# A change to a kernel

A Trainium2 kernel in raw Bass. Each change is traced through the code before it is run; then its result is given, and at the end why.

## The inputs

From the reference program:

~~~python
kernel_name = 'mk_xattn_ffn_d2_seqx_r8_4cdc60'
~~~

The reference program's inputs, by name, type and shape:

~~~text
x: float32 [2, 512, 128]
ctx_1024: float32 [2, 77, 128]
mask_Bx1x1xS2_if1: int32 [2, 1, 1, 77]
L0_xattn_Wq: float32 [128, 128]
L0_xattn_bq: float32 [128]
L0_xattn_Wk: float32 [128, 128]
L0_xattn_bk: float32 [128]
L0_xattn_Wv: float32 [128, 128]
L0_xattn_bv: float32 [128]
L0_xattn_Wo: float32 [128, 128]
L0_xattn_bo: float32 [128]
L0_ffn_rW1: float32 [64, 128]
L0_ffn_rb1: float32 [64]
L0_ffn_ln_g: float32 [64]
L0_ffn_ln_b: float32 [64]
L0_ffn_rW2: float32 [8, 64]
L0_ffn_rb2: float32 [8]
L0_ffn_qW: float32 [8, 128, 128]
L0_ffn_qb: float32 [8, 128]
L0_ffn_kW: float32 [8, 128, 128]
L0_ffn_kb: float32 [8, 128]
L0_ffn_vW: float32 [8, 128, 128]
L0_ffn_vb: float32 [8, 128]
L0_ffn_oW: float32 [8, 128, 128]
L0_ffn_ob: float32 [8, 128]
L1_xattn_W: float32 [128, 128]
L1_xattn_b: float32 [128]
L1_ffn_Wqkv: float32 [6, 128, 3072]
L1_ffn_q_scale: float32 [6, 64]
L1_ffn_k_scale: float32 [6, 64]
L1_ffn_Wo: float32 [6, 1024, 128]
L1_ffn_ln_g: float32 [6, 128]
L1_ffn_ln_b: float32 [6, 128]
L1_ffn_W1: float32 [6, 128, 682]
L1_ffn_b1: float32 [6, 682]
L1_ffn_W2: float32 [6, 341, 128]
L1_ffn_b2: float32 [6, 128]
~~~

## The kernel

This version passes the check below. Parts that the changes do not touch are left out, as marked.

~~~python
from contextlib import ExitStack
import concourse.bass as bass
from concourse import mybir
F32 = mybir.dt.float32
BF16 = mybir.dt.bfloat16
I32 = mybir.dt.int32
ALU = mybir.AluOpType
ACT = mybir.ActivationFunctionType
AX = mybir.AxisListType
B, S, E, SC = 2, 512, 128, 77
NT = B * S // 128
TB = S // 128
H, DH = 16, 8
HG = 4
NE, RH = 8, 64
DEPTH, HL, DL, W = 6, 16, 64, 32
INNER = HL * DL
HP = HL // 2
FI = 341
FC = ((0, 128), (128, 128), (256, 85))
# ... lines 21 to 39 left out
        self.PM = self.ps("PM", [128, 2, 512])
# ... lines 41 to 45 left out
    def sb(self, name, shape, dt=F32):
        return self.ctx.enter_context(self.nc.sbuf_tensor(name, shape, dt))
# ... lines 48 to 51 left out
class Chain:
    def __init__(self, eng, sem):
        self.eng, self.sem, self.n = eng, sem, 0
    def add(self, ins):
        self.n += 1
        ins.then_inc(self.sem, 1)
    def wait(self):
        self.eng.wait_ge(self.sem, self.n)
# ... lines 60 to 62 left out
class Event:
    def __init__(self, sem, per, credit=0):
        self.sem, self.per, self.credit = sem, per, credit
    def at(self, layer, idx):
        return layer * self.per + (idx + 1 + self.credit)
class Norm:
# ... lines 69 to 71 left out
    def vector(self, dve, chain):
# ... lines 73 to 79 left out
        v.tensor_scalar(m.STD[:, :], m.MV[:, :, 1], LN_EPS, None, ALU.add).then_inc(self.var, 1)
        dve.wait_ge(self.std, 1)
        chain.link(v.reciprocal(m.RSTD[:, :], m.STD[:, :]))
        for n in range(NT):
            v.tensor_scalar(self.dst[:, n, :], self.src[:, n, :], m.MV[:, n, 0:1], m.RSTD[:, n:n + 1],
                            ALU.subtract, ALU.mult).then_inc(self.xn, 1)
    def scalar(self, act):
# ... lines 87 to 89 left out
        for b in range(B if self.transposed else 0):
            act.wait_ge(self.t, b + 1)
            s.activation(m.XNT[:, b * S:(b + 1) * S], m.PM[:, b, :], ACT.Copy).then_inc(self.done, 1)
# ... lines 93 to 104 left out
def stage_a(nc, shared, d):
    with ExitStack() as ctx:
        m = shared.within(ctx)
        X, XNT, CTX, CTXT, PA, PM, PV, PX = m.X, m.XNT, m.CTX, m.CTXT, m.PA, m.PM, m.PV, m.PX
        WQ, WK, WV = (m.sb(n, [128, HG * 128]) for n in ("WQ", "WK", "WV"))
        WO = m.sb("WO", [128, HG, E])
# ... lines 111 to 131 left out
        with nc.Block() as block:
# ... lines 133 to 204 left out
            def _(act):
# ... lines 206 to 225 left out
                for n in range(NT):
                    act.wait_ge(shifted, n + 1)
                    nc.scalar.activation(P[:, n % 2], P[:, n % 2], ACT.Exp, scale=SCALE).then_inc(exped, 1)
                    for q in range(4):
# ... lines 230 to 233 left out
                        nc.scalar.activation(PT[:, 4 * q:4 * q + 4, :], PM[0:SC, k % 2, :].rearrange("k (j q) -> k j q", j=4),
                                             ACT.Copy).then_inc(turned_out, 1)
# ... lines 236 to 238 left out
                    nc.scalar.activation(OT[:, :, :], PV[:, :].rearrange("p (g q) -> p g q", g=HG), ACT.Copy).then_inc(mixed_out, 1)
            @block.vector
            def _(dve):
# ... lines 242 to 248 left out
                v.tensor_tensor(BO[:, :], BO[:, :], PV[:, 0:E], ALU.add).then_inc(added, 1)
                def shift(n):
# ... lines 251 to 254 left out
                    v.tensor_tensor(p.rearrange("p (g j) k -> p g j k", j=4), PA[:, :, 0:4 * SC].rearrange("p g (j k) -> p g j k", j=4),
                                    bc(bc(MASK[:, b, :], 1, [128, 4, SC]), 1, [128, HG, 4, SC]), ALU.add).then_inc(read, 1)
# ... lines 257 to 259 left out
                def weigh(n):
# ... lines 261 to 264 left out
                    v.tensor_tensor(p, p, bc(REC[:, :], 2, [128, H, SC]), ALU.mult).then_inc(weighted, 1)
                shift(0)
                dve.wait_ge(bv_rep, 1)
                for n in range(NT + 1):
                    if n < NT:
                        weigh(n)
                    if n:
                        dve.wait_ge(projected, n)
                        chain.link(v.tensor_tensor(X[:, n - 1, :], X[:, n - 1, :], PX[:, 0:E], ALU.add))
                        v.tensor_tensor(X[:, n - 1, :], X[:, n - 1, :], BO[:, :], ALU.add).then_inc(added, 1)
                    if n + 1 < NT:
                        shift(n + 1)
def stage_b_router(nc, shared, d, GATE):
    with ExitStack() as ctx:
        m = shared.within(ctx)
        X, XNT, PA, PM, PV, PX = m.X, m.XNT, m.PA, m.PM, m.PV, m.PX
        W1, W2, OW = m.sb("RW1", [128, RH]), m.sb("RW2", [RH, NE]), m.sb("ROW", [128, NE * E])
# ... lines 282 to 292 left out
        with nc.Block() as block:
# ... lines 294 to 330 left out
            def _(act):
# ... lines 332 to 336 left out
                s.activation(HT[:, :].rearrange("p (b q) -> p b q", b=B), PM[0:RH, :, :], ACT.Copy).then_inc(q["turned_out"], 1)
# ... lines 338 to 340 left out
                s.activation(GT[:, :].rearrange("p (b q) -> p b q", b=B), PM[0:NE, :, :], ACT.Copy).then_inc(q["gturned_out"], 1)
            @block.vector
            def _(dve):
# ... lines 344 to 357 left out
                v.tensor_scalar(m.STD[:, :], m.MV[:, :, 1], LN_EPS, None, ALU.add).then_inc(q["var"], 1)
# ... lines 359 to 387 left out
                v.tensor_tensor(GATE[:, :, :], EXP[:, :, :], bc(REC[:, :], 2, log), ALU.mult).then_inc(q["gated"], 1)
                dve.wait_ge(q["const"], 1)
                v.tensor_tensor(C[:, :], OB[:, :], PV[0:NE, 0:E], ALU.add).then_inc(q["cready"], 1)
                dve.wait_ge(q["base"], 1)
                v.tensor_tensor(X[:, :, :], X[:, :, :], PA[:, 1:3, :].rearrange("p b (t e) -> p (b t) e", t=TB), ALU.add).then_inc(q["added"], 1)
# ... lines 393 to 396 left out
KQ = TERMS * DH
# ... lines 398 to 414 left out
EARLY = ("q", "k", "v", "rows")
USES = sum(len(slot_uses(False, False, g)) for g in range(NG))
def use(e, g, what):
    first = isinstance(e, int) and e == 0
    last = isinstance(e, int) and e == NE - 1
    before = len(EARLY) if first else len(EARLY) - 3 + e * USES
# ... lines 421 to 423 left out
def stage_b_experts(nc, shared, d, GATE):
    with ExitStack() as ctx:
        m = shared.within(ctx)
        X, XNT, PA, PM, PV, PX = m.X, m.XNT, m.PA, m.PM, m.PV, m.PX
        QW, KW = m.sb("EQW", [128, E]), m.sb("EKW", [128, E])
        QB, KB = m.sb("EQB", [128, 1]), m.sb("EKB", [128, 1])
        VW, OW = m.sb("EVW", [128, 128]), m.sb("EOW", [128, E])
# ... lines 431 to 447 left out
        filled, drained = m.sem("e_filled"), m.sem("e_drained")
# ... lines 449 to 457 left out
        with nc.Block() as block:
            @block.sync
            def _(sp):
# ... lines 461 to 465 left out
                def take_out(e, b):
                    k = e * B + b
                    for i in range(2):
                        sp.wait_ge(parted, k * 2 + (i + 1))
                        for part, (at, n) in enumerate(RUNS):
                            for r in range(2):
                                x = PARTS[64 * r:64 * r + 64, i]
                                src = x[:, part:part + 1, :].broadcast_to([64, n, S]) if i == 0 else x[:, 0:n, :]
                                sp.dma_start(park[b, i, r, at:at + n].rearrange("t x n -> x t n"), src).then_inc(parked, 16)
# ... lines 475 to 480 left out
                def slot(e, g, first, last):
                    uses = [w for _, w in slot_uses(first, last, g)]
# ... lines 483 to 490 left out
                    if g == 2 and not last:
                        sp.wait_ge(filled, use(e, 1, "v"))
                        load(VW, "vWT", e + 1, v_in)
                    if g == 1 and not first:
                        sp.wait_ge(filled, use(e, 0, "o"))
# ... lines 496 to 510 left out
            def _(pool):
                gp = nc.gpsimd
                def split(e, b, first_use):
                    for i in range(2):
                        k = (e * B + b) * 2 + i
                        pool.wait_ge(drained, first_use + i)
                        if not (isinstance(k, int) and k < 2):
                            pool.wait_ge(parked, (e * B + b) * PARK)
                        pool.sem_inc(pool_passed, 1)
# ... lines 520 to 524 left out
                        pool.sem_inc(pool_passed, 1)
# ... lines 526 to 528 left out
                def split_maxima(e, g):
                    k, x = e * NG + g, NM[:, g % 2]
                    pool.wait_ge(maxed, k * 16 + 16)
                    pool.sem_inc(pool_passed, 1)
# ... lines 533 to 536 left out
                    pool.sem_inc(pool_passed, 1)
# ... lines 538 to 540 left out
                def slot(e, g, first, last):
                    uses = [w for _, w in slot_uses(first, last, g)]
# ... lines 543 to 560 left out
            def _(pe):
                def scratch(n):
                    if not (isinstance(n, int) and n == 1):
                        pe.wait_ge(drained, n - 1)
                def proj(e, b, what, n):
# ... lines 566 to 569 left out
                    pe.matmul(PX[:, :], lhsT=w[:, 0:E], rhs=XNT[:, b * S:(b + 1) * S], start=True, stop=True).then_inc(filled, 1)
                def values(e, b, n):
# ... lines 572 to 577 left out
                    mm.then_inc(filled, 1)
                def turn4(src, n):
# ... lines 580 to 583 left out
                    mm.then_inc(filled, 1)
# ... lines 585 to 587 left out
                def out_proj(e, n, b):
# ... lines 589 to 594 left out
                    mm.then_inc(filled, 1)
# ... lines 596 to 683 left out
            def _(act):
# ... lines 685 to 692 left out
                def proj_out(e, b, what, n):
                    k = (e * B + b) * 2
                    act.wait_ge(filled, n)
                    if not (isinstance(k, int) and k == 0):
                        act.wait_ge(parted, k)
                    i, bias = (0, QB) if what == "q" else (1, KB)
                    s_.activation(Q32[:, i, :], PX[:, :], ACT.Identity, bias=bias[:, :]).then_inc(drained, 1)
                def values_out(b, n):
                    act.wait_ge(filled, n)
                    s_.activation(VP[:, b, :, :, 0:DH], PX[:, :].rearrange("p (t h d) -> p t h d", t=TB, h=H), ACT.Copy).then_inc(drained, 1)
                def rows_out(e, g, n):
                    k = e * NG + g
                    act.wait_ge(filled, n)
                    if not (isinstance(k, int) and k < 2):
                        act.wait_ge(rows_in, (k - 1) * 64)
                    s_.activation(ROWS[:, g % 2, :], PX[0:12, :], ACT.Copy).then_inc(drained, 1)
                def rows_sent(g, n):
                    act.wait_ge(drained, n)
                    for j in range(4):
                        at = 64 * (j % 2) + KQ
                        act.dma_start(QX[at:at + 3, g // HG, 2 * (g % HG) + j // 2, :], ROWS[3 * j:3 * j + 3, g % 2, :]).then_inc(rows_in, 16)
                def mix_out(k, g):
                    act.wait_ge(mixed, 4 * k + 4)
                    s_.activation(AVS[:, g % 2, :], PV[:, :], ACT.Copy).then_inc(mixed_out, 1)
                def ont_out(n):
                    act.wait_ge(filled, n)
                    s_.activation(ONT[:, :], PX[:, :], ACT.Copy).then_inc(drained, 1)
# ... lines 720 to 752 left out
            def _(dve):
                v = nc.vector
                def maxima(e, g, s):
                    t, pair = s // 2, 1 - s % 2
                    for r in range(2):
                        j = 2 * pair + r
                        dve.wait_ge(qscored, (e * NG + g) * 16 + (2 * s + r + 1))
                        v.tensor_reduce(NM[:, g % 2, t, j, 0:1], PM[:, r, :], AX.X, ALU.max, negate=True).then_inc(maxed, 1)
                def normalise(e, g, n, k):
                    b, hg = g // HG, g % HG
                    dve.wait_ge(filled, n)
# ... lines 764 to 767 left out
                    v.tensor_tensor(RSG[:, :, :], RS[:, :, :], bc(GC[:, b * TB:(b + 1) * TB], 2, [128, TB, 4]), ALU.mult).then_inc(normed, 1)
                    dve.wait_ge(normed, 2 * k + 2)
                    v.tensor_tensor(ON[:, b, :, hg * 32:(hg + 1) * 32].rearrange("p t (j d) -> p t j d", j=4), av[:, :, :, 0:DH],
                                    bc(RSG[:, :, :], 3, [128, TB, 4, DH]), ALU.mult).then_inc(drained, 1)
                def add_out(b, n):
                    dve.wait_ge(filled, n)
                    x = X[:, b * TB:(b + 1) * TB, :]
                    v.tensor_tensor(x, x, PX[:, :].rearrange("p (t e) -> p t e", t=TB), ALU.add).then_inc(drained, 1)
                def slot(e, g, first, last):
                    gp, ep = (g - 1) % NG, e - int(g == 0)
                    (e1, g1), (e2, g2) = (ahead(e, g, i) for i in (1, 2))
                    uses = [w for _, w in slot_uses(first, last, g)]
# ... lines 780 to 803 left out
def stage_c(nc, shared, d, V):
    with ExitStack() as ctx:
        m = shared.within(ctx)
        X, XNT, CTX, CTXT, PA, PM, PX = m.X, m.XNT, m.CTX, m.CTXT, m.PA, m.PM, m.PX
# ... lines 808 to 813 left out
        with nc.Block() as block:
# ... lines 815 to 847 left out
            def _(act):
# ... lines 849 to 853 left out
                s.activation(PT[:, :].rearrange("p (b q) -> p b q", b=B), PM[0:SC, :, :], ACT.Copy).then_inc(q["turned_out"], 1)
                act.wait_ge(q["mixed"], 1)
                s.activation(CO[:, :].rearrange("p (b q) -> p b q", b=B), PA[:, 2:4, :], ACT.Copy).then_inc(q["mixed_out"], 1)
            @block.vector
            def _(dve):
# ... lines 859 to 869 left out
                v.tensor_tensor(P[:, :, :], P[:, :, :], bc(REC[:, :], 2, wide), ALU.mult).then_inc(q["weighted"], 1)
# ... lines 871 to 875 left out
def layer_order():
    forward = {(0, 0): [("f1a", None)], (0, 1): [("f1b", None)], (1, 0): [("f2", None)],
               (1, 1): [("f3", 0)], (1, 2): [("f3", 1), ("f3", 2)], (1, 3): [("f4", None)]}
    order = []
    for k in range(NT + 5):
        s, o = k - 2, k - 3
        if k == PERIOD:
            order.append((k, -5, "early", None))
        if 0 <= s < NT:
            order.append((k, 0, "score", s))
        if 1 <= k <= NT:
            order.append((k, 5, "vin", k - 1))
        if k in (0, TB):
            order.append((k, 1, "shift", k // TB))
        for c in range(4):
            at = 10 * (c + 1)
            if k <= NT:
                order.append((k, at, "proj", (k, c)))
            if c == 0 and 0 <= o < NT:
                order.append((k, at + -1, "pturn", o))
            if c == 1 and 0 <= s < NT:
                order.append((k, at + 1, "exp", s))
            if c == 2 and 0 <= s < NT:
                order.append((k, at + 3, "weigh", s))
            if c in (1, 2) and 0 <= o < NT:
                order.append((k, at + 4, ("mix", "oturn")[c - 1], o))
            if c == 3 and 0 <= o < NT:
                order.append((k, at + 5, "out", o))
            for b in range(B):
                for name, x in forward.get((k - TB * (b + 1) - 3, c), []):
                    order.append((k, at + (1 if name in ("f1a", "f2") else 6), name, b if x is None else 3 * b + x))
        if k < NT:
            order.append((k, 48, "vout", k))
        if k == NT + 2:
            order.append((k, 49, "output", None))
        if k == NT + 4:
            order.append((k, 49, "late", None))
    return order
FIRST = [(0, name, n) for k, at, name, n in layer_order() if k < PERIOD]
LAST = [(1, name, n) for k, at, name, n in layer_order() if k >= PERIOD]
BODY = [(k // PERIOD, name, n) for k, at, name, n in sorted(layer_order(), key=lambda x: (x[0] % PERIOD, x[1], -x[0]))]
class Bank:
    def __init__(self, filled, drained, uses):
        self.filled, self.drained = filled, drained
        self.first, self.body, self.last = ([(back, u) for back, name, n in order for u in uses(name, n)] for order in (FIRST, BODY, LAST))
    def number(self, layer, use_):
        back = int((1, use_) in self.body)
        body = layer + back
        if isinstance(body, int) and body == 0:
            return self.first.index((back, use_)) + 1
        before = (body - 1) * len(self.body) + len(self.first)
# ... lines 927 to 932 stand in the diff
        X, Y, PA, PM, PV, PX = m.X, m.Y, m.PA, m.PM, m.PV, m.PX
        WQKV, WO = m.sb("DWQKV", [128, 3 * INNER]), m.sb("DWO", [128, HP, E])
        W1, W2 = m.sb("DW1", [128, 2 * FI]), m.sb("DW2", [128, 3, E])
        COLS = m.sb("DCOLS", [128, 8])
        B2 = m.sb("DB2", [128, E])
        SCL, ROT = m.sb("DSCL", [128, 4, DL]), m.sb("DROT", [128, 4, TB, DL])
        TAB = m.sb("DTAB", [128, 4, TB, DL])
        MASK = m.sb("DMASK", [128, 2, DL])
# ... lines 941 to 947 stand in the diff
        KT = m.sb("DKT", [128, B, HP, W + S])
        P = m.sb("DP", [128, 2, HL, DL])
        MAX, SUM, REC = (m.sb(n, [128, 2, HL]) for n in ("DMAX", "DSUM", "DREC"))
        VT = m.sb("DVT", [128, 2, 2, 512])
        vpark = nc.dram_tensor("d_vpark", (B, W + S, 2, HP * DL), F32, kind="Internal").ap()
        PT, OT = m.sb("DPT", [128, HP, 128]), m.sb("DOT", [128, HP, 128])
        XL, XLT = m.XN[:, 0:TB, :], m.XN[:, TB:NT, :].rearrange("p t e -> p (t e)")
        GE, U = m.XNT[:, :].rearrange("p (i n) -> p i n", i=2), m.sb("DU", [128, 3, S])
        norm = Norm(m, "d_norm", X, Y, transposed=False)
        step, padded, const = m.sem("d_step"), m.sem("d_padded"), m.sem("d_const")
        w_in, s_in = m.sem("d_w_in"), m.sem("d_s_in")
        o_in, r_in = m.sem("d_o_in"), m.sem("d_r_in")
        finished, stored = m.sem("d_finished"), m.sem("d_stored")
        sp_passed, zeroed, vparked, vloaded = m.sem("d_sp_passed"), m.sem("d_zeroed"), m.sem("d_vparked"), m.sem("d_vloaded")
        pe_passed, pool_passed, dve_passed = m.sem("d_pe_passed"), m.sem("d_pool_passed"), m.sem("d_dve_passed")
        def ev(name, per, credit=0):
            return Event(m.sem("d_" + name), per, credit)
        tables = ev("tables", 1)
# ... lines 966 to 973 stand in the diff
        joined, rooted = ev("joined", 2 * NT), ev("rooted", 4 * NT)
        roped = ev("roped", 4 * NT, 2)
        turned, turned_out = ev("turned", 4 * NT, 4), ev("turned_out", 4 * NT, 1)
        banded = m.sem("d_banded")
        scored, masked, maxed = ev("scored", NT), ev("masked", NT, 1), ev("maxed", NT)
        shifted, exped, wsum, wrec = (ev(x, NT) for x in ("shifted", "exped", "wsum", "wrec"))
        pturned, pturned_out, mixed, weighted = (ev(x, 2 * NT) for x in ("pturned", "pturned_out", "mixed", "weighted"))
        oturned, ot_out = ev("oturned", 2 * NT, 4), ev("ot_out", 2 * NT, 2)
        added = ev("added", NT)
        xs = bank("xs", lambda name, n: [(name, n)] if name in ("shift", "f1a") else [])
# ... lines 984 to 986 left out
        with nc.Block() as block:
            @block.sync
            def _(sp):
                def early(i):
                    sp.dma_start(WQKV[:, :], d["WqkvR"][i].rearrange("o p n -> (o p) n")).then_inc(w_in, 16)
                    sp.dma_start(SCL[:, :, :], d["scales"][i].broadcast_to([128, 4, DL])).then_inc(s_in, 16)
                flat = lambda x: x.rearrange("o p n -> (o p) n")
                def output(i):
                    sp.dma_start(WO[:, :, :].rearrange("p h e -> p (h e)"), flat(d["WoR"][i])).then_inc(o_in, 16)
                def late(i):
                    for dst, src in ((W1[:, :], flat(d["W1"][i])), (W2[:, :, :].rearrange("p c e -> p (c e)"), flat(d["W2R"][i])),
                                     (COLS[:, :], flat(d["cols"][i])), (B2[:, :], d["b2R"][i].broadcast_to([128, E]))):
                        sp.dma_start(dst, src).then_inc(r_in, 16)
                sp.dma_start(ROT[:, :, :, :], d["rot"]).then_inc(const, 16)
# ... lines 1001 to 1008 stand in the diff
                    sp.dma_start(vpark[b, W + t * 128:W + (t + 1) * 128, :, :].rearrange("p r e -> p (r e)"),
                                 VT[:, n % 2, :, :].rearrange("p r e -> p (r e)")).then_inc(vparked, 16)
                def vin(layer, n):
                    b, t = divmod(n, TB)
                    sp.wait_ge(vparked, 16 * (layer * NT + n + 1))
                    sp.sem_inc(sp_passed, 1)
                    if not (isinstance(layer, int) and layer == 0 and n < 3):
                        sp.wait_ge(mixed.sem, mixed.at(layer, 2 * (n - 3 if n >= 3 else (-2, -1, -3)[n]) + 1))
                        sp.sem_inc(sp_passed, 1)
                    for par in range(2):
                        for half in range(2):
                            at = t * 128 + W * half
                            dst = V[64 * par + W * half:64 * par + W * half + W, n % 3, :, par, :, :].rearrange("p w h e -> p w (h e)")
                            src = vpark[b, at:at + 4 * W, par, :].rearrange("(w j) e -> j w e", j=W)
                            sp.dma_start(dst, src).then_inc(vloaded, 16)
                def piece(layer, name, n, nxt):
                    if name == "vout":
                        vout(layer, n)
# ... lines 1027 to 1033 stand in the diff
                        early(nxt)
                    elif name == "output" and nxt is not None:
                        sp.wait_ge(pv.filled, pv.number(layer, ("out", NT - 1)))
                        sp.sem_inc(sp_passed, 1)
                        output(nxt)
                    elif name == "late" and nxt is not None:
                        sp.wait_ge(y_done.sem, y_done.at(layer, B - 1))
                        sp.sem_inc(sp_passed, 1)
# ... lines 1042 to 1046 left out
                for b in range(B):
                    sp.dma_start(vpark[b, 0:W, :, :].rearrange("j r (q e) -> (j r q) e", e=HP * W),
                                 KT[:, b, :, 0:W]).then_inc(zeroed, 16)
                sp.wait_ge(zeroed, 32)
                for back, name, n in FIRST:
                    piece(0, name, n, None)
                with sp.Fori(1, DEPTH) as layer:
                    nxt = bass.ds(layer, 1)
                    for back, name, n in BODY:
                        piece(layer - back, name, n, nxt)
                for back, name, n in LAST:
                    piece(DEPTH - back, name, n, None)
# ... lines 1059 to 1062 left out
            def _(pool):
                g = nc.gpsimd
                g.memset(HALF[:, :], -0.5).then_inc(padded, 1)
                g.memset(XS[:, :, :], 0.0).then_inc(padded, 1)
                g.memset(KT[:, :, :, 0:W], 0.0).then_inc(padded, 1)
                pool.wait_ge(padded, 3)
                pool.wait_ge(const, 32)
                pool.sem_inc(roped.sem, roped.credit)
                def piece(layer, name, n):
                    if name == "shift" and n == 0:
                        pool.wait_ge(s_in, layer * 16 + 16)
                        pool.wait_ge(rotated.sem, rotated.at(layer, -1))
                        pool.sem_inc(pool_passed, 1)
                        for i in range(4):
                            ins = g.tensor_tensor(TAB[:, i, :, :], ROT[:, i, :, :], bc(SCL[:, i, :], 1, [128, TB, DL]), ALU.mult)
                        ins.then_inc(tables.sem, 1)
                    elif name == "proj" and n[0] < NT:
# ... lines 1080 to 1083 left out
                        pool.wait_ge(rotated.sem, rotated.at(layer, k))
                        pool.wait_ge(turned.sem, turned.at(layer, k - 4))
                        queries = n[1] < 2
                        g.tensor_tensor(qr, r1, r2, ALU.add).then_inc(roped.sem if queries else joined.sem, 1)
                        pool.wait_ge(floored.sem, floored.at(layer, k))
                        g.tensor_tensor(rn, rn, HALF[:, 0:8], ALU.pow).then_inc(rooted.sem, 1)
                        if not queries:
                            pool.wait_ge(joined.sem, joined.at(layer, 2 * n[0] + n[1] - 2))
                            pool.wait_ge(rooted.sem, rooted.at(layer, k))
                            g.tensor_tensor(qr.rearrange("p (h e) -> p h e", h=8), qr.rearrange("p (h e) -> p h e", h=8),
                                            bc(rn, 2, [128, 8, DL]), ALU.mult).then_inc(roped.sem, 1)
                    elif name == "f1b":
                        pool.wait_ge(lifted.sem, lifted.at(layer, n))
                        g.tensor_tensor(m.RSTD[:, 0:TB], m.STD[:, 0:TB], HALF[:, 0:TB], ALU.pow).then_inc(fstd.sem, 1)
                for back, name, n in FIRST:
                    piece(0, name, n)
                with pool.Fori(1, DEPTH) as layer:
                    for back, name, n in BODY:
                        piece(layer - back, name, n)
                for back, name, n in LAST:
                    piece(DEPTH - back, name, n)
            @block.tensor
            def _(pe):
                for e in (turned, oturned):
                    pe.sem_inc(e.sem, e.credit)
                pe.wait_ge(padded, 3)
                def piece(layer, name, n):
                    def wait(e, idx):
                        pe.wait_ge(e.sem, e.at(layer, idx))
                    def free(bank_, use_):
# ... lines 1114 to 1119 stand in the diff
                        k = 4 * n + c
                        if n < NT:
                            if t == 0 and c == 0:
# ... lines 1123 to 1131 stand in the diff
                            for i in range(4):
# ... lines 1133 to 1142 stand in the diff
                            pe.wait_ge(banded, 2)
                        wait(turned_out, 4 * n + 3)
                        wait(masked, n - 1)
                        pe.sem_inc(pe_passed, 1)
                        for par in range(2):
                            pe.matmul(PA[:, par, :], lhsT=EYE[:, :], rhs=bc(BAND[:, int(t > 0), :], 1, [128, HP, DL]),
                                      start=True, stop=False, skip_group_check=True)
                        for hp in range(HP):
                            for w in range(4):
                                for par in range(2):
                                    r = slice(64 * par, 64 * par + 64)
                                    mm = pe.matmul(PA[32 * w:32 * w + 32, par, hp * DL:(hp + 1) * DL],
                                                   lhsT=QT[r, n % 2, hp, w * W:(w + 1) * W],
                                                   rhs=KT[r, b, hp, t * 128 + w * W:t * 128 + (w + 2) * W], start=False, stop=True,
# ... lines 1157 to 1167 left out
                    def mix(n):
                        wait(pturned_out, 2 * n + 1)
                        pe.wait_ge(vloaded, 64 * (layer * NT + n + 1))
                        pe.sem_inc(pe_passed, 1)
                        for hp in range(HP):
                            for w in range(4):
                                mm = pe.matmul(PA[32 * w:32 * w + 32, 2 + hp // 4, hp % 4 * 128:(hp % 4 + 1) * 128], lhsT=PT[:, hp, w * W:(w + 1) * W],
# ... lines 1175 to 1185 left out
                    def out_proj(n):
# ... lines 1187 to 1189 left out
                        free(pv, ("out", n))
                        for hp in range(HP):
                            mm = pe.matmul(PV[:, 0:E], lhsT=OT[:, hp, :], rhs=WO[:, hp, :], start=hp == 0, stop=hp == HP - 1)
                        mm.then_inc(pv.filled, 1)
                    def turn_batch(what, b, src):
                        free(pv, (what, b))
                        for t in range(TB):
                            mm = turn(m, pe, PV[:, t * 128:(t + 1) * 128], src(t))
                        mm.then_inc(pv.filled, 1)
# ... lines 1199 to 1201 left out
                    elif name == "proj":
                        proj(*n)
# ... lines 1204 to 1216 left out
                    elif name == "f1b":
                        pe.wait_ge(xs.drained, xs.number(layer, ("f1a", n)))
                        turn_batch(name, n, lambda t: XS[:, n, W + t * 128:W + (t + 1) * 128])
                    elif name == "f2":
                        wait(xl_made, n)
                        turn_batch(name, n, lambda t: XL[:, t, :])
                    elif name == "f3":
                        c = n % 3
                        at, k = FC[c]
# ... lines 1226 to 1237 stand in the diff
                                mm = pe.matmul(PV[:, t * 128:(t + 1) * 128], lhsT=U[0:k, c, t * 128:(t + 1) * 128], rhs=W2[0:k, c, :],
                                               start=c == 0, stop=c == 2)
                        mm.then_inc(pv.filled, 1)
                for back, name, n in FIRST:
                    piece(0, name, n)
                with pe.Fori(1, DEPTH) as layer:
                    for back, name, n in BODY:
                        piece(layer - back, name, n)
                for back, name, n in LAST:
                    piece(DEPTH - back, name, n)
            @block.scalar
            def _(act):
                s = nc.scalar
                norm.scalar(act)
                for e in (turned_out, ot_out):
                    act.sem_inc(e.sem, e.credit)
                act.wait_ge(padded, 3)
                def piece(layer, name, n):
                    def wait(e, idx):
                        act.wait_ge(e.sem, e.at(layer, idx))
                    def drained(bank_, use_):
                        act.wait_ge(bank_.drained, bank_.number(layer, use_))
                    def shift(b):
                        act.wait_ge(pv.filled, pv.number(layer, (name, b)))
                        s.activation(XS[0:64, b, W:W + S], PV[0:64, :], ACT.Copy).then_inc(xs.filled, 1)
                        s.activation(XS[64:128, b, W + 1:W + S], PV[64:128, 0:S - 1], ACT.Copy).then_inc(pv.drained, 1)
                        drained(pv, (name, b))
                        s.sem_inc(xs.drained, 1)
                    if name == "shift":
                        shift(n)
                    elif name == "proj":
# ... lines 1269 to 1291 stand in the diff
                    elif name == "pturn":
                        for q in range(2):
                            wait(pturned, 2 * n + q)
                            s.activation(PT[:, 4 * q:4 * q + 4, :], PA[:, 2 + q, :].rearrange("p (h q) -> p h q", h=4), ACT.Copy).then_inc(pturned_out.sem, 1)
                    elif name == "oturn":
                        for q in range(2):
                            wait(oturned, 2 * n + q)
                            s.activation(OT[:, 4 * q:4 * q + 4, :], PA[:, 2 + q, :].rearrange("p (h q) -> p h q", h=4), ACT.Copy).then_inc(ot_out.sem, 1)
                    elif name == "f1a":
                        shift(n)
                    elif name == "f2":
                        act.wait_ge(r_in, layer * 64 + 64)
                        act.wait_ge(pv.filled, pv.number(layer, (name, n)))
                        s.activation(XLT[:, :], PV[:, :], ACT.Identity, bias=COLS[:, 1:2], scale=COLS[:, 0:1]).then_inc(pv.drained, 1)
                        drained(pv, (name, n))
# ... lines 1307 to 1316 stand in the diff
                    for back, name, n in BODY:
                        piece(layer - back, name, n)
                for back, name, n in LAST:
                    piece(DEPTH - back, name, n)
            @block.vector
            def _(dve):
                v = nc.vector
                chain = Chain(dve, step)
# ... lines 1325 to 1329 left out
                for e in (summed, rotated, masked, y_done):
                    dve.sem_inc(e.sem, e.credit)
                def piece(layer, name, n):
                    def wait(e, idx):
                        dve.wait_ge(e.sem, e.at(layer, idx))
                    def stands(bank_, use_):
                        dve.wait_ge(bank_.filled, bank_.number(layer, use_))
                    def drained(bank_, use_):
                        dve.wait_ge(bank_.drained, bank_.number(layer, use_))
# ... lines 1339 to 1350 stand in the diff
                        v.tensor_tensor(r2[:, :, 32:64], x[:, :, 0:32], bc(tab[:, 1, 32:64], 1, [128, 8, 32]), ALU.mult).then_inc(rotated.sem, 1)
                        wait(squared, k)
                        v.tensor_reduce(SS[:, k % 2, :], SQ[:, k % 2, :].rearrange("p (h e) -> p h e", h=8), AX.X, ALU.add).then_inc(summed.sem, 1)
                        wait(summed, k)
                        v.tensor_scalar(RN[:, n[0] % 2, 8 * c:8 * c + 8], SS[:, k % 2, :], 1e-24, None, ALU.max).then_inc(floored.sem, 1)
                    elif name == "score":
                        p, t = P[:, n % 2], n % TB
                        wait(scored, n)
                        wait(oturned, 2 * (n - 2) + 1)
                        wait(rooted, 4 * n + 1)
                        v.tensor_tensor(p.rearrange("p (h r) k -> p r h k", r=2), PA[:, 0:2, :].rearrange("p r (h k) -> p r h k", h=HP),
                                        bc(RN[:, n % 2, 0:HL].rearrange("p (h r) -> p r h", r=2), 3, [128, 2, HP, DL]), ALU.mult).then_inc(masked.sem, 1)
# ... lines 1363 to 1366 left out
                    elif name == "weigh":
                        wait(exped, n)
                        v.tensor_reduce(SUM[:, n % 2, :], P[:, n % 2], AX.X, ALU.add).then_inc(wsum.sem, 1)
                        wait(wsum, n)
                        v.reciprocal(REC[:, n % 2, :], SUM[:, n % 2, :]).then_inc(wrec.sem, 1)
                    elif name == "mix":
                        wait(wrec, n)
                        for q in range(2):
                            h = slice(8 * q, 8 * q + 8)
                            wait(mixed, 2 * n + q)
                            v.tensor_tensor(P[:, n % 2, h, :], PA[:, 2 + q, :].rearrange("p (h e) -> p h e", h=8),
                                            bc(REC[:, n % 2, h], 2, [128, 8, DL]), ALU.mult).then_inc(weighted.sem, 1)
                    elif name == "out":
                        stands(pv, (name, n))
                        v.tensor_tensor(Y[:, n, :], Y[:, n, :], PV[:, 0:E], ALU.add).then_inc(pv.drained, 1)
                        drained(pv, (name, n))
                        dve.sem_inc(added.sem, 1)
                    elif name == "f1b":
                        stands(pv, (name, n))
# ... lines 1386 to 1389 left out
                        dve.sem_inc(dve_passed, 1)
# ... lines 1391 to 1394 left out
                        v.tensor_scalar(m.STD[:, 0:TB], m.MV[:, 0:TB, 1], LN_EPS, None, ALU.add).then_inc(lifted.sem, 1)
                        wait(fstd, n)
                        for t in range(TB):
                            ins = v.tensor_scalar(XL[:, t, :], PV[:, t * 128:(t + 1) * 128], m.MV[:, t, 0:1], m.RSTD[:, t:t + 1],
                                                  ALU.subtract, ALU.mult)
                        ins.then_inc(pv.drained, 1)
                        drained(pv, (name, n))
                        dve.sem_inc(xl_made.sem, 1)
                    elif name == "f3":
# ... lines 1404 to 1413 stand in the diff
                        wait(y_half, n)
                        stands(pv, (name, n))
                        v.tensor_tensor(y, y, PV[:, :].rearrange("p (t e) -> p t e", t=TB), ALU.add).then_inc(pv.drained, 1)
                        drained(pv, (name, n))
                        dve.sem_inc(y_done.sem, 1)
                for back, name, n in FIRST:
                    piece(0, name, n)
                with dve.Fori(1, DEPTH) as layer:
                    for back, name, n in BODY:
                        piece(layer - back, name, n)
                for back, name, n in LAST:
                    piece(DEPTH - back, name, n)
                for n in range(NT):
                    v.tensor_tensor(m.XN[:, n, :], X[:, n, :], Y[:, n, :], ALU.add).then_inc(finished, 1)
# ... lines 1428 to 1437 left out
def constants(np):
    f = np.float32
    half = np.arange(0, DL, 2, dtype=f)
    inv_freq = (f(1.0) / f(10000.0) ** (half / f(DL))).astype(f)
# ... lines 1442 to 1444 left out
    base = ((half + f(0.4 * DL)) / f(1.4 * DL)).astype(f)
    power = ((pos - S // 2) / (W // 2)).astype(f)
# ... lines 1447 to 1452 left out
    i, j = np.arange(W)[:, None], np.arange(2 * W)[None, :]
    seen = (j - W <= i) & (j >= i)
    band = np.where(seen, 0, NEG).astype(f)
    band = np.tile(band, (4, 1))
    first = band.copy()
    first[0:W, 0:W] = NEG
    return {"ident": np.eye(128, dtype=f), "rot": rot, "band": np.stack([first, band], 1),
# ... lines 1460 to 1503 left out
    for i, (at, k) in enumerate(FC):
# ... lines 1505 to 1517 left out
~~~

## The check

Each version is built for the chip and then run in the instruction-level simulator with its race detector on. The run must end, and the outputs must be finite and agree with the reference within bounds. A version can fail by a data race, a semaphore race, a deadlock, NaN or inf, wrong values, a read of memory that it has not written, or a refusal by the build. The simulator fills memory that was never written with NaN and refuses most reads of bytes that still belong to an earlier tile.

## Change 1, to the kernel above

~~~diff
--- before.py
+++ after.py
@@ -927,6 +927,18 @@
         if isinstance(body, int) and body == DEPTH:
             return before + (self.last.index((back, use_)) + 1)
         return before + (self.body.index((back, use_)) + 1)
+    def previous(self, layer, use_):
+        back = int((1, use_) in self.body)
+        body = layer + back
+        order = self.body
+        if isinstance(body, int):
+            order = self.first if body == 0 else self.last if body == DEPTH else self.body
+        i = order.index((back, use_))
+        if i:
+            return body - order[i - 1][0], order[i - 1][1]
+        if isinstance(body, int) and body == 0:
+            return None
+        return body - 1 - self.body[-1][0], self.body[-1][1]
 def stage_d(nc, shared, d, V, out):
     with ExitStack() as ctx:
         m = shared.within(ctx)
@@ -941,7 +953,7 @@
         HALF = m.sb("DHALF", [128, 8])
         BAND, EYE = m.sb("DBAND", [128, 2, DL], BF16), m.sb("DEYE", [128, 128], BF16)
         XS = m.sb("DXS", [128, B, W + S])
-        RAW, SQ = m.sb("DRAW", [128, 2, 512]), m.sb("DSQ", [128, 2, 512])
+        SQ = m.sb("DSQ", [128, 2, 512])
         R1, R2, QR = m.sb("DR1", [128, 2, 512]), m.sb("DR2", [128, 2, 512]), m.sb("DQR", [128, 4, 512])
         SS, RN = m.sb("DSS", [128, 2, 8]), m.sb("DRN", [128, 2, 32])
         QT = m.sb("DQT", [128, 2, HP, 128])
@@ -966,8 +978,19 @@
         def bank(name, uses):
             return Bank(m.sem(f"d_{name}_filled"), m.sem(f"d_{name}_drained"), uses)
         pv = bank("pv", lambda name, n: [(name, n)] if name in ("shift", "out", "f1a", "f1b", "f2", "f4") else [])
-        pm0 = bank("pm0", lambda name, n: [("qk", 4 * n[0] + n[1])] if name == "proj" and n[0] < NT else [("gate", n)] if name == "f3" else [])
-        pm1 = bank("pm1", lambda name, n: [("v", 2 * n[0] + n[1] // 2)] if name == "proj" and n[0] < NT and n[1] % 2 == 0 else [("a", n)] if name == "f3" else [])
+        def pm_uses(want, kinds):
+            def uses(name, n):
+                u = []
+                if name == "proj" and n[0] < NT:
+                    u.append((n[1] // 2, "qk", 4 * n[0] + n[1]))
+                    if n[1] % 2 == 0:
+                        u.append((1 - n[1] // 2, "v", 2 * n[0] + n[1] // 2))
+                if name == "f3":
+                    u += [(1, "gate", n), (0, "a", n)]
+                return [(kind, i) for at, kind, i in u if at == want and kind in kinds]
+            return uses
+        pm = [bank(f"pm{i}", pm_uses(i, ("qk", "v", "gate", "a"))) for i in range(2)]
+        pm_out = [bank(f"pm{i}_out", pm_uses(i, ("v", "gate", "a"))) for i in range(2)]
         squared = ev("squared", 4 * NT)
         summed, rotated = ev("summed", 4 * NT, 2), ev("rotated", 4 * NT, 2)
         floored = ev("floored", 4 * NT)
@@ -1001,8 +1024,9 @@
                 sp.dma_start(MASK[:, :, :], d["band"]).then_inc(const, 16)
                 def vout(layer, n):
                     b, t = divmod(n, TB)
-                    sp.wait_ge(pm1.drained, pm1.number(layer, ("v", 2 * n + 1)))
-                    sp.sem_inc(sp_passed, 1)
+                    for half in range(2):
+                        sp.wait_ge(pm_out[1 - half].drained, pm_out[1 - half].number(layer, ("v", 2 * n + half)))
+                        sp.sem_inc(sp_passed, 1)
                     if not (isinstance(layer, int) and layer == 0):
                         sp.wait_ge(vloaded, 64 * (layer * NT + n))
                         sp.sem_inc(sp_passed, 1)
@@ -1027,7 +1051,7 @@
                     elif name == "vin":
                         vin(layer, n)
                     elif name == "early" and nxt is not None:
-                        sp.wait_ge(pm0.filled, pm0.number(layer, ("qk", 4 * NT - 1)))
+                        sp.wait_ge(pm[1].filled, pm[1].number(layer, ("qk", 4 * NT - 1)))
                         sp.sem_inc(sp_passed, 1)
                         sp.wait_ge(tables.sem, tables.at(layer, 0))
                         sp.sem_inc(sp_passed, 1)
@@ -1114,6 +1138,18 @@
                         number = bank_.number(layer, use_)
                         if not (isinstance(number, int) and number == 1):
                             pe.wait_ge(bank_.drained, number - 1)
+                    def free_pm(i, use_):
+                        before = pm[i].previous(layer, use_)
+                        if before is None:
+                            return
+                        at, (kind, k) = before
+                        if kind == "qk":
+                            pe.wait_ge(rotated.sem, rotated.at(at, k))
+                            pe.sem_inc(pe_passed, 1)
+                            pe.wait_ge(squared.sem, squared.at(at, k))
+                        else:
+                            pe.wait_ge(pm_out[i].drained, pm_out[i].number(at, (kind, k)))
+                        pe.sem_inc(pe_passed, 1)
                     def proj(n, c):
                         b, t = divmod(n, TB)
                         wv = WQKV[:, 2 * INNER:].rearrange("p (h r e) -> p r h e", r=2, e=DL)
@@ -1123,9 +1159,10 @@
                                 pe.wait_ge(xs.drained, xs.number(layer, ("shift", b)))
                             if k == 0:
                                 pe.wait_ge(w_in, layer * 16 + 16)
-                            free(pm0, ("qk", k))
-                            pe.matmul(PM[:, 0, :], lhsT=XS[:, b, W + t * 128:W + (t + 1) * 128], rhs=WQKV[:, c * 512:(c + 1) * 512],
-                                      start=True, stop=True).then_inc(pm0.filled, 1)
+                            i = c // 2
+                            free_pm(i, ("qk", k))
+                            pe.matmul(PM[:, i, :], lhsT=XS[:, b, W + t * 128:W + (t + 1) * 128], rhs=WQKV[:, c * 512:(c + 1) * 512],
+                                      start=True, stop=True).then_inc(pm[i].filled, 1)
                         if n:
                             wait(roped, k - 4)
                             wait(turned_out, k - 5)
@@ -1133,10 +1170,10 @@
                                 mm = turn(m, pe, PX[:, i * 128:(i + 1) * 128], QR[:, k % 4, i * 128:(i + 1) * 128])
                             mm.then_inc(turned.sem, 1)
                         if n < NT and c % 2 == 0:
-                            free(pm1, ("v", 2 * n + c // 2))
-                            pe.sem_inc(pe_passed, 1)
-                            pe.matmul(PM[:, 1, :], lhsT=XS[:, b, W + t * 128:W + (t + 1) * 128], rhs=wv[:, c // 2],
-                                      start=True, stop=True).then_inc(pm1.filled, 1)
+                            i = 1 - c // 2
+                            free_pm(i, ("v", 2 * n + c // 2))
+                            pe.matmul(PM[:, i, :], lhsT=XS[:, b, W + t * 128:W + (t + 1) * 128], rhs=wv[:, c // 2],
+                                      start=True, stop=True).then_inc(pm[i].filled, 1)
                     def score(n):
                         b, t = divmod(n, TB)
                         if n == 0:
@@ -1226,12 +1263,12 @@
                         if c == 0:
                             pe.wait_ge(r_in, layer * 64 + 64)
                             wait(xlt_out, n // 3)
-                        free(pm0, ("gate", n))
-                        pe.matmul(PM[0:k, 0, :], lhsT=W1[:, FI + at:FI + at + k], rhs=XLT[:, :], start=True, stop=True).then_inc(pm0.filled, 1)
-                        free(pm1, ("a", n))
-                        pe.matmul(PM[0:k, 1, :], lhsT=W1[:, at:at + k], rhs=XLT[:, :], start=True, stop=True).then_inc(pm1.filled, 1)
+                        free_pm(1, ("gate", n))
+                        pe.matmul(PM[0:k, 1, :], lhsT=W1[:, FI + at:FI + at + k], rhs=XLT[:, :], start=True, stop=True).then_inc(pm[1].filled, 1)
+                        free_pm(0, ("a", n))
+                        pe.matmul(PM[0:k, 0, :], lhsT=W1[:, at:at + k], rhs=XLT[:, :], start=True, stop=True).then_inc(pm[0].filled, 1)
                     elif name == "f4":
-                        pe.wait_ge(pm1.drained, pm1.number(layer, ("a", 3 * n + 2)))
+                        pe.wait_ge(pm_out[0].drained, pm_out[0].number(layer, ("a", 3 * n + 2)))
                         free(pv, ("f4", n))
                         for t in range(TB):
                             for c, (at, k) in enumerate(FC):
@@ -1269,23 +1306,21 @@
                         n, c = n
                         k = 4 * n + c
                         if n < NT:
-                            act.wait_ge(pm0.filled, pm0.number(layer, ("qk", k)))
-                            wait(rotated, k - 2)
-                            s.activation(RAW[:, k % 2, :], PM[:, 0, :], ACT.Copy).then_inc(pm0.drained, 1)
+                            i = c // 2
+                            act.wait_ge(pm[i].filled, pm[i].number(layer, ("qk", k)))
+                            wait(summed, k - 2)
+                            s.activation(SQ[:, k % 2, :], PM[:, i, :], ACT.Square).then_inc(squared.sem, 1)
                         if n:
                             wait(turned, k - 4)
                             hp, nb, tb = (c % 2) * 4, (n - 1) // TB, (n - 1) % TB
                             dst = QT[:, (n - 1) % 2, hp:hp + 4, :] if c < 2 else KT[:, nb, hp:hp + 4, W + tb * 128:W + (tb + 1) * 128]
                             s.activation(dst, PX[:, :].rearrange("p (h q) -> p h q", h=4), ACT.Copy).then_inc(turned_out.sem, 1)
-                        if n < NT:
-                            drained(pm0, ("qk", k))
-                            wait(summed, k - 2)
-                            s.activation(SQ[:, k % 2, :], RAW[:, k % 2, :], ACT.Square).then_inc(squared.sem, 1)
-                            if c % 2 == 0:
-                                act.wait_ge(pm1.filled, pm1.number(layer, ("v", 2 * n + c // 2)))
-                                if c == 0 and not (isinstance(layer, int) and layer == 0 and n < 2):
-                                    act.wait_ge(vparked, 16 * (layer * NT + n - 1))
-                                s.activation(VT[:, n % 2, c // 2, :], PM[:, 1, :], ACT.Copy).then_inc(pm1.drained, 1)
+                        if n < NT and c % 2 == 0:
+                            i, half = 1 - c // 2, ("v", 2 * n + c // 2)
+                            act.wait_ge(pm[i].filled, pm[i].number(layer, half))
+                            if c == 0 and not (isinstance(layer, int) and layer == 0 and n < 2):
+                                act.wait_ge(vparked, 16 * (layer * NT + n - 1))
+                            s.activation(VT[:, n % 2, c // 2, :], PM[:, i, :], ACT.Copy).then_inc(pm_out[i].drained, 1)
                     elif name == "exp":
                         wait(shifted, n)
                         s.activation(P[:, n % 2], P[:, n % 2], ACT.Exp, scale=QK_SCALE).then_inc(exped.sem, 1)
@@ -1307,10 +1342,10 @@
                         s.sem_inc(xlt_out.sem, 1)
                     elif name == "f3":
                         k = FC[n % 3][1]
-                        act.wait_ge(pm0.filled, pm0.number(layer, ("gate", n)))
+                        act.wait_ge(pm[1].filled, pm[1].number(layer, ("gate", n)))
                         if n >= 2:
-                            drained(pm1, ("a", n - 2))
-                        s.activation(GE[0:k, n % 2, :], PM[0:k, 0, :], ACT.Gelu, bias=COLS[0:k, 5 + n % 3:6 + n % 3]).then_inc(pm0.drained, 1)
+                            drained(pm_out[0], ("a", n - 2))
+                        s.activation(GE[0:k, n % 2, :], PM[0:k, 1, :], ACT.Gelu, bias=COLS[0:k, 5 + n % 3:6 + n % 3]).then_inc(pm_out[1].drained, 1)
                 for back, name, n in FIRST:
                     piece(0, name, n)
                 with act.Fori(1, DEPTH) as layer:
@@ -1339,12 +1374,13 @@
                     if name == "proj" and n[0] < NT:
                         t, c = n[0] % TB, n[1]
                         k = 4 * n[0] + c
-                        x = RAW[:, k % 2, :].rearrange("p (h e) -> p h e", h=8)
+                        i = c // 2
+                        x = PM[:, i, :].rearrange("p (h e) -> p h e", h=8)
                         r1, r2 = (r[:, k % 2, :].rearrange("p (h e) -> p h e", h=8) for r in (R1, R2))
                         tab = TAB[:, 2 * (c // 2):2 * (c // 2) + 2, t, :]
                         if k == 0:
                             wait(tables, 0)
-                        dve.wait_ge(pm0.drained, pm0.number(layer, ("qk", k)))
+                        stands(pm[i], ("qk", k))
                         wait(roped, k - 2)
                         v.tensor_tensor(r1, x, bc(tab[:, 0], 1, [128, 8, DL]), ALU.mult).then_inc(step, 1)
                         v.tensor_tensor(r2[:, :, 0:32], x[:, :, 32:64], bc(tab[:, 1, 0:32], 1, [128, 8, 32]), ALU.mult).then_inc(step, 1)
@@ -1404,10 +1440,10 @@
                         c = n % 3
                         k = FC[c][1]
                         dve.wait_ge(r_in, layer * 64 + 64)
-                        stands(pm1, ("a", n))
-                        drained(pm0, ("gate", n))
-                        v.scalar_tensor_tensor(U[0:k, c, :], PM[0:k, 1, :], COLS[0:k, 2 + c:3 + c], GE[0:k, n % 2, :],
-                                               ALU.add, ALU.mult).then_inc(pm1.drained, 1)
+                        stands(pm[0], ("a", n))
+                        drained(pm_out[1], ("gate", n))
+                        v.scalar_tensor_tensor(U[0:k, c, :], PM[0:k, 0, :], COLS[0:k, 2 + c:3 + c], GE[0:k, n % 2, :],
+                                               ALU.add, ALU.mult).then_inc(pm_out[0].drained, 1)
                     elif name == "f4":
                         y = Y[:, n * TB:(n + 1) * TB, :]
                         v.tensor_tensor(y, y, bc(B2[:, :], 1, [128, TB, E]), ALU.add).then_inc(y_half.sem, 1)
~~~

### Trace

1. The hunks, in order.
- `Bank.previous`: new; names the use before a given one.
- `RAW` removed from SBUF.
- `pm0`, `pm1` become `pm[i]` (qk, v, gate, a) and `pm_out[i]` (v, gate, a); four banks, two more semaphore pairs.
- `vout`: two waits on `pm_out[1 - half].drained`.
- `early`: waits on `pm[1].filled`.
- `free_pm`: new TensorE wait on `rotated` and `squared`, or on `pm_out[i].drained`.
- qk matmul into `PM[:, c // 2]`; v matmul into `PM[:, 1 - c // 2]`.
- f3: gate into `PM[.., 1]`, a into `PM[.., 0]`; f4 waits on `pm_out[0]`.
- ScalarE: Square reads `PM[:, i, :]` directly; the Copy to `RAW` is gone; `VT` and Gelu reads move.
- VectorE: `x` becomes `PM[:, i, :]`, the wait becomes `stands(pm[i], ("qk", k))`; f3 reads move.

2. Shapes. `PM` is `[128, 2, 512]` fp32: 512 × 4 = 2048 bytes per half, one 2 KiB bank each. No PSUM is added; SBUF shrinks by 2 × 512 × 4 = 4096 bytes per partition. Each VectorE `tensor_tensor` now takes `x` from PSUM and `tab` from `TAB` in SBUF: one PSUM input, which is the allowed number. GpSimd reads only `r1`, `r2`, `qr`, `rn`.

3. Order of uses for token tile n, leaving f3 aside. c=0: qk 4n in bank 0, v 2n in bank 1. c=1: qk 4n+1 in bank 0. c=2: qk 4n+2 in bank 1, v 2n+1 in bank 0. c=3: qk 4n+3 in bank 1. So bank 0 sees qk 4n, qk 4n+1, v 2n+1; bank 1 sees v 2n, qk 4n+2, qk 4n+3. Does TensorE issue in the list order? In `proj` qk and v go to different banks, and f3 writes each bank once, so each bank's list follows piece order, and each matmul adds 1 to `pm[i].filled`. The numbers match: layer 0, qk 0 is use 1 of `pm[0]`, qk 1 use 2, v 1 use 3.

4. `previous`. For an integer `body` of 0 it indexes `first`; i = 0 gives None, so the first matmul of each bank has no wait. Inside the loop with i = 0 it returns `body - 1 - self.body[-1][0]` with the last use of the body. Is that right for the first loop trip, where the predecessor lies in FIRST? The line defining `PERIOD` is left out. The last PM use of a period is a back-0 piece if the period ends on a proj or f3 step that FIRST also holds; that cannot be settled from the printed lines, and nothing below rests on it.

5. TensorE overwriting a qk result. Take qk 1 in bank 0, layer 0: before is ("qk", 0). `rotated.at(0, 0)` = 0 + 1 + 2 = 3, and VectorE gives the credit of 2 by `dve.sem_inc(e.sem, e.credit)`, so 3 means the third `tensor_tensor` for k=0 has completed. `squared.at(0, 0)` = 1 is the Square for k=0. Middle case, v 5 (n=2, c=2, bank 0): before is qk 9, waits `rotated` >= 12 and `squared` >= 10. Last, qk 31: before is qk 30, `rotated` >= 33, `squared` >= 31. The first two VectorE reads increment `step` only, ahead of the third on a queue that the Trainium skill, "PSUM — Partial Sum Buffer", calls strict FIFO. Both reading engines are thus named in `free_pm`.

6. Deadlock in these waits? TensorE qk k needs VectorE rotation k-1, which needs `roped` k-3, made by GpSimd from `rotated`, `turned` k-7, `floored`; all belong to earlier steps. ScalarE Square k waits `summed` k-2, whose reduce waits `squared` k-2. Each wait points to a lower k, so no cycle forms here.

7. The two readers of a qk result. In the passing code ScalarE alone read `PM[:, 0, :]`, and VectorE waited on `pm0.drained` and read `RAW`. That removed wait also put VectorE after ScalarE's PSUM access. Now ScalarE runs `act.wait_ge(pm[i].filled, ...)`, `wait(summed, k - 2)`, then `s.activation(SQ[:, k % 2, :], PM[:, i, :], ACT.Square)`. VectorE runs `stands(pm[i], ("qk", k))`, `wait(roped, k - 2)`, then three `tensor_tensor` on `x = PM[:, i, :]`. Does any line order the Square against these three reads?
- VectorE's `wait(squared, k)` stands after the third read, before the reduce; it does not precede them.
- ScalarE's old `wait(rotated, k - 2)` is removed, and nothing waits on `rotated` k.
- `summed` k-2 orders Square k after VectorE's work on k-2 only.
- `roped` k-2 leads through GpSimd to `rotated` k-2 and at most to `floored` k-2, hence at most to `squared` k-2.

8. First trip, k=0, layer 0. ScalarE: `pm[0].filled` >= 1; `summed.at(0, -2)` = -1 + 2 = 1, met by the credit. VectorE: `tables` >= 1, `pm[0].filled` >= 1, `roped.at(0, -2)` = 1, met by GpSimd's credit. Is there a path through `tables`? It comes from GpSimd after `s_in` and the `rotated` credit, with no ScalarE link. Both engines are released by the same matmul increment and read bank 0 of `PM` on all 128 partitions, all four quadrants. The same holds for k=17 (bank 0) and k=31 (bank 1). The Trainium skill, "PSUM — Partial Sum Buffer", states that two engines on one bank and quadrant at once raise `PSUM_COLLISION`, a ScalarE read with a VectorE read included, and that colliding readers mostly get wrong data. This pair is unordered on every qk step: a PSUM bank conflict.

9. `VT` copy. v 2n in bank 1 is read by ScalarE after `pm[1].filled`; the bank's earlier VectorE reads were finished before the matmul by `free_pm`. `pm_out[1].drained` gets increments from ScalarE only (v even, gate). `pm_out[0].drained` gets them from ScalarE (v odd) and VectorE (a); each follows a matmul whose chain of `free_pm` waits passes the previous drain, so the increments are ordered.

10. `vout`: half 0 waits `pm_out[1]` for ("v", 2n), half 1 waits `pm_out[0]` for ("v", 2n+1), matching step 3. `early`: qk 31 has c=3, bank 1, and is the last TensorE reader of `WQKV` in the layer, after v 15 at c=2.

11. f3: Gelu reads bank 1 on ScalarE, `scalar_tensor_tensor` reads bank 0 on VectorE after `drained(pm_out[1], ("gate", n))`, which covers `GE`. `GE` reuse is held by `drained(pm_out[0], ("a", n - 2))`; f4 waits on ("a", 3n+2) in `pm_out[0]`, where "a" is listed. Consistent with the swap.

12. Weighing. Counts, operands and space hold, and no wait cycle was found. The missing order between the ScalarE Square and the VectorE rotation reads of one `PM` bank exists on every schedule and is met at k=0 of layer 0 in `stage_d`. Both accesses are reads, so some chance remains that the detector lets it by; the forecast is a data race reported as a PSUM bank conflict.

Verdict before the run: it fails with a data race (chance of passing: 17 in 100).

### Result

The version failed with a data race.

~~~text
PsumBankConflict: PSUM bank conflict (core 0): DVE READ(PM) and the earlier Activation READ(PM) both use PSUM bank 4, partitions 0-31, and nothing orders them: the earlier instruction is Activation instruction #1074 and engine DVE is only synchronized with Activation instructions through #1073.
Prior Instruction I-11839 : ACT Activation wait:S[d_summed]>=1 out=[dt.float32@DSQ_set:[[1024, 128], [1, 512]]] in=[dt.float32@PM_set:[[1024, 128], [1, 512]], 0, 1, 0] func=ActivationFunctionType.Square  update:S[d_squared]++1
Current Instruction I-12796 : DVE TensorTensor wait:S[d_roped]>=1 out=[dt.float32@DR1_set:[[1024, 128], [1, 512]]] in=[dt.float32@PM_set:[[1024, 128], [1, 512]], dt.float32@DTAB_set:[[1024, 128], [0, 8], [1, 64]]] op=AluOpType.mult  update:S[d_step]++1
~~~

## Trying a fix

Steps 7 and 8 found this: the named pair is the `Square` of k=0, Activation #1074 incrementing `d_squared`, and the first rotation `tensor_tensor`, waiting `d_roped` >= 1. `stands(pm[i], ("qk", k))` is too weak; VectorE must await `squared` k, which also implies the fill.

~~~diff
--- before.py
+++ after.py
@@ -1381,5 +1381,5 @@
                         if k == 0:
                             wait(tables, 0)
-                        stands(pm[i], ("qk", k))
+                        wait(squared, k)
                         wait(roped, k - 2)
                         v.tensor_tensor(r1, x, bc(tab[:, 0], 1, [128, 8, DL]), ALU.mult).then_inc(step, 1)
~~~

`squared` k now orders all three rotation reads after the Square, and through it after the matmul. `free_pm` still holds the next write until both readers finish. Square k needs only the fill and `summed` k-2 besides earlier ScalarE work, so no cycle appears. The later `wait(squared, k)` becomes redundant. A second fault hidden by the first, perhaps in `previous` across loop trips, is the main risk; passing is likely. Chance of passing: 88 in 100.

The patched version passed the check.

The pass confirms that ordering the Square ahead of the three rotation reads cures the fault without hiding another that the check finds; it was not run on a chip. The try's "VectorE must await `squared` k" is stricter than the rule, which would also allow the other order, with the Square held until `rotated` k (not run). The patch gives up their overlap, which the rule forbids on one bank and quadrant, and keeps the removal of `RAW`. The later `wait(squared, k)` and TensorE's wait on `squared` in `free_pm` are left implied. The printed f3 readers use different banks and need no mending.

## Why change 1 failed

The rule that decides the case comes from the Trainium skill, "PSUM — Partial Sum Buffer": two engines may not access one bank and quadrant at once, two reads included. Before the change ScalarE alone read the qk result from `PM`, and VectorE read `RAW` in SBUF after `pm0.drained`. By that page a run on a chip goes wrong when the reads overlap: `PSUM_COLLISION`, status 1004, and mostly wrong data for the readers (not run).

The trace in hindsight. Steps 7 and 8 decided it. Three sentences were too wide, without touching the verdict. Step 2's "GpSimd reads only `r1`, `r2`, `qr`, `rn`" leaves out `HALF` in the proj piece, `ROT` and `SCL` in the shift piece and `m.STD` in the f1b piece; none of the operands printed for GpSimd is in PSUM. Step 6's "TensorE qk k needs VectorE rotation k-1" holds directly only where the bank's previous use is a qk, which occurs only at odd c; at c=0 and c=2 that use, where there is one, is a v or an f3 product, and `free_pm` waits on `pm_out[i].drained`. Step 7's "nothing waits on `rotated` k" holds for ScalarE's printed lines, but GpSimd waits on it in its proj piece and TensorE in `free_pm`. Step 4 left the first loop trip of `previous` open because `PERIOD` is left out; the patched version keeps `previous` unchanged, and the simulator found no fault there. Step 12's doubt whether a read against a read is flagged is settled: it is. Step 6 took GpSimd's waits with the first lines of its proj piece left out; the patched version shows no deadlock. The trace named no second fault.

To carry over. When a change removes an SBUF staging copy so that ScalarE and VectorE both read one matmul result from the same PSUM bank and quadrant, check that a semaphore orders one engine's read after the other's, ahead of the first access. A shared wait on the matmul's completion does not order the two readers.
